# First full kernel: cross-attention plus routed and shared expert FFN on five engines with hand-placed semaphores

A Trainium2 kernel in raw Bass, reviewed for correctness before it was run.

## The reference

~~~python
import numpy as np
import jax
import jax.numpy as jnp
def _softmax(x, axis=-1):
    return jax.nn.softmax(x, axis=axis)
def _gelu(x):
    return jax.nn.gelu(x, approximate=True)
def _silu(x):
    return jax.nn.silu(x)
def _sigmoid(x):
    return jax.nn.sigmoid(x)
def _layernorm(x, axis=-1, eps=1e-05):
    m = jnp.mean(x, axis=axis, keepdims=True)
    v = jnp.var(x, axis=axis, keepdims=True)
    return (x - m) / jnp.sqrt(v + eps)
def _scatter_add(tgt, idx, src, axis=0):
    return tgt.at[idx].add(src)
def _segment_sum(src, seg, n):
    return jax.ops.segment_sum(src, seg, n)
kernel_name = 'mk_xattn_ffn_d1_seqx_r8_ed7b4d'
def setup_inputs(seed: int=0):
    np.random.seed(seed)
    _w = jnp.asarray
    def _rec_inputs():
        import jax
        import jax.numpy as jnp
        _rk = jax.random.key(seed)
        x = -0.0002928 + 1 * jax.random.normal(jax.random.fold_in(_rk, 1), (2, 512, 128), jnp.float32)
        _lenS = 512 - jax.random.randint(jax.random.fold_in(_rk, 7), (2,), 0, max(1, 512 // 4) + 1, jnp.int32)
        _lenS2 = 32 - jax.random.randint(jax.random.fold_in(_rk, 8), (2,), 0, max(1, 32 // 4) + 1, jnp.int32)
        _ctx_1024P = jax.random.normal(jax.random.fold_in(_rk, 11), (2, 16, 128), jnp.float32)
        _ctx_1024c = jax.random.dirichlet(jax.random.fold_in(_rk, 511), 0.3 * jnp.ones((16,), jnp.float32), (2, 32))
        _ctx_1024t = jnp.einsum('bsk,bkd->bsd', _ctx_1024c, _ctx_1024P)
        _ctx_1024t = _ctx_1024t * jax.lax.rsqrt(jnp.mean(jnp.square(_ctx_1024t)) + 1e-12) * 0.953939
        ctx_1024 = -1.39393e-06 + 0.999914 * (_ctx_1024t + 0.3 * jax.random.normal(jax.random.fold_in(_rk, 611), (2, 32, 128), jnp.float32))
        return (x, ctx_1024)
    x, ctx_1024 = _rec_inputs()
    def _L0_xattn_setup():
        import jax, jax.numpy as jnp
        import numpy as np
        N_HEADS = 16
        HIDDEN = 128
        HEAD = HIDDEN // N_HEADS
        key = jax.random.key(seed)
        ks = jax.random.split(key, 11)
        B, S, H = (2, 256, HIDDEN)
        s = 1.0 / np.sqrt(H)
        return {'query': jax.random.normal(ks[0], (B, S, H), jnp.float32), 'key': jax.random.normal(ks[1], (B, S, H), jnp.float32), 'value': jax.random.normal(ks[2], (B, S, H), jnp.float32), 'Wq': jax.random.normal(ks[3], (H, H), jnp.float32) * s, 'bq': jnp.zeros((H,), jnp.float32), 'Wk': jax.random.normal(ks[4], (H, H), jnp.float32) * s, 'bk': jnp.zeros((H,), jnp.float32), 'Wv': jax.random.normal(ks[5], (H, H), jnp.float32) * s, 'bv': jnp.zeros((H,), jnp.float32), 'Wo': jax.random.normal(ks[6], (H, H), jnp.float32) * s, 'bo': jnp.zeros((H,), jnp.float32)}
    _L0_xattn_all = _L0_xattn_setup()
    _L0_xattn_in = {k: v for k, v in _L0_xattn_all.items() if k in ('Wq', 'bq', 'Wk', 'bk', 'Wv', 'bv', 'Wo', 'bo')}
    del _L0_xattn_all
    def _L0_ffn_setup():
        import jax, jax.numpy as jnp
        import numpy as np
        H = 128
        I = 64
        E = 32
        TOP_K = 6
        N_GROUP = 8
        TOPK_GROUP = 4
        SCALE = 2.5
        N_SHARED = 2
        SI = I * N_SHARED
        B, S = (2, 128)
        key = jax.random.key(seed)
        ks = jax.random.split(key, 8)
        x = jax.random.normal(ks[0], (B, S, H), jnp.float32)
        gate_weight = jax.random.normal(ks[1], (E, H), jnp.float32) * 0.02
        e_score_correction_bias = jax.random.normal(ks[2], (E,), jnp.float32) * 0.01
        experts_gate_up = jax.random.normal(ks[3], (E, 2 * I, H), jnp.float32) * 0.02
        experts_down = jax.random.normal(ks[4], (E, H, I), jnp.float32) * 0.02
        shared_gate_w = jax.random.normal(ks[5], (SI, H), jnp.float32) * 0.02
        shared_up_w = jax.random.normal(ks[6], (SI, H), jnp.float32) * 0.02
        shared_down_w = jax.random.normal(ks[7], (H, SI), jnp.float32) * 0.02
        return {'x': x, 'gate_weight': gate_weight, 'e_score_correction_bias': e_score_correction_bias, 'experts_gate_up': experts_gate_up, 'experts_down': experts_down, 'shared_gate_w': shared_gate_w, 'shared_up_w': shared_up_w, 'shared_down_w': shared_down_w}
    _L0_ffn_all = _L0_ffn_setup()
    _L0_ffn_in = {k: v for k, v in _L0_ffn_all.items() if k in ('gate_weight', 'e_score_correction_bias', 'experts_gate_up', 'experts_down', 'shared_gate_w', 'shared_up_w', 'shared_down_w')}
    del _L0_ffn_all
    return {'x': x, 'ctx_1024': ctx_1024, 'L0_xattn_Wq': _L0_xattn_in['Wq'], 'L0_xattn_bq': _L0_xattn_in['bq'], 'L0_xattn_Wk': _L0_xattn_in['Wk'], 'L0_xattn_bk': _L0_xattn_in['bk'], 'L0_xattn_Wv': _L0_xattn_in['Wv'], 'L0_xattn_bv': _L0_xattn_in['bv'], 'L0_xattn_Wo': _L0_xattn_in['Wo'], 'L0_xattn_bo': _L0_xattn_in['bo'], 'L0_ffn_gate_weight': _L0_ffn_in['gate_weight'], 'L0_ffn_e_score_correction_bias': _L0_ffn_in['e_score_correction_bias'], 'L0_ffn_experts_gate_up': _L0_ffn_in['experts_gate_up'], 'L0_ffn_experts_down': _L0_ffn_in['experts_down'], 'L0_ffn_shared_gate_w': _L0_ffn_in['shared_gate_w'], 'L0_ffn_shared_up_w': _L0_ffn_in['shared_up_w'], 'L0_ffn_shared_down_w': _L0_ffn_in['shared_down_w']}
def reference(x, ctx_1024, L0_xattn_Wq, L0_xattn_bq, L0_xattn_Wk, L0_xattn_bk, L0_xattn_Wv, L0_xattn_bv, L0_xattn_Wo, L0_xattn_bo, L0_ffn_gate_weight, L0_ffn_e_score_correction_bias, L0_ffn_experts_gate_up, L0_ffn_experts_down, L0_ffn_shared_gate_w, L0_ffn_shared_up_w, L0_ffn_shared_down_w):
    import jax
    import jax.numpy as jnp
    def _L0_xattn_ref(query, key, value, Wq, bq, Wk, bk, Wv, bv, Wo, bo):
        import jax, jax.numpy as jnp
        import numpy as np
        N_HEADS = 16
        HIDDEN = 128
        HEAD = HIDDEN // N_HEADS
        B, Sq, H = query.shape
        Sk = key.shape[1]
        q = (query @ Wq + bq).reshape(B, Sq, N_HEADS, HEAD).transpose(0, 2, 1, 3)
        k = (key @ Wk + bk).reshape(B, Sk, N_HEADS, HEAD).transpose(0, 2, 1, 3)
        v = (value @ Wv + bv).reshape(B, Sk, N_HEADS, HEAD).transpose(0, 2, 1, 3)
        scores = jnp.einsum('bhqd,bhkd->bhqk', q, k) / np.sqrt(HEAD).astype(np.float32)
        attn = jax.nn.softmax(scores, axis=-1)
        out = jnp.einsum('bhqk,bhkd->bhqd', attn, v)
        out = out.transpose(0, 2, 1, 3).reshape(B, Sq, H)
        return out @ Wo + bo
    def _L0_ffn_ref(x, gate_weight, e_score_correction_bias, experts_gate_up, experts_down, shared_gate_w, shared_up_w, shared_down_w):
        import jax, jax.numpy as jnp
        import numpy as np
        H = 128
        I = 64
        E = 32
        TOP_K = 6
        N_GROUP = 8
        TOPK_GROUP = 4
        SCALE = 2.5
        N_SHARED = 2
        SI = I * N_SHARED
        B, S = (2, 128)
        b, s, h = x.shape
        xf = x.reshape(-1, h)
        T = xf.shape[0]
        logits = xf.astype(jnp.float32) @ gate_weight.astype(jnp.float32).T
        scores = jax.nn.sigmoid(logits)
        sfc = scores + e_score_correction_bias[None, :]
        gs = E // N_GROUP
        group_scores = sfc.reshape(T, N_GROUP, gs).max(axis=-1)
        _, gidx = jax.lax.top_k(group_scores, TOPK_GROUP)
        gmask = jnp.zeros((T, N_GROUP), bool).at[jnp.arange(T)[:, None], gidx].set(True)
        smask = jnp.repeat(gmask, gs, axis=1)
        masked = jnp.where(smask, sfc, 0.0)
        _, topk_idx = jax.lax.top_k(masked, TOP_K)
        tw = jnp.take_along_axis(scores, topk_idx, axis=1)
        tw = tw / (tw.sum(-1, keepdims=True) + 1e-20)
        tw = (tw * SCALE).astype(xf.dtype)
        combine = jnp.zeros((T, E), xf.dtype).at[jnp.arange(T)[:, None], topk_idx].add(tw)
        def expert_step(acc, inp):
            gu, dn, c = inp
            g = xf @ gu[:I].T
            u = xf @ gu[I:].T
            o = jax.nn.silu(g) * u @ dn.T
            return (acc + c[:, None] * o, None)
        routed, _ = jax.lax.scan(expert_step, jnp.zeros_like(xf), (experts_gate_up, experts_down, combine.T))
        sh = jax.nn.silu(xf @ shared_gate_w.T) * (xf @ shared_up_w.T)
        shared_out = sh @ shared_down_w.T
        return (routed + shared_out).reshape(b, s, h)
    x = x + _L0_xattn_ref(_layernorm(x, axis=-1), ctx_1024, ctx_1024, L0_xattn_Wq, L0_xattn_bq, L0_xattn_Wk, L0_xattn_bk, L0_xattn_Wv, L0_xattn_bv, L0_xattn_Wo, L0_xattn_bo)
    x = x + _L0_ffn_ref(_layernorm(x, axis=-1), L0_ffn_gate_weight, L0_ffn_e_score_correction_bias, L0_ffn_experts_gate_up, L0_ffn_experts_down, L0_ffn_shared_gate_w, L0_ffn_shared_up_w, L0_ffn_shared_down_w)
    return x
_drawn_inputs = setup_inputs
def setup_inputs(seed=0):
    import zlib
    import numpy as np
    out = dict(_drawn_inputs(seed))
    spreads = {'L0_xattn_bq': (0.0, 0.299),
     'L0_xattn_bk': (0.0, 0.8),
     'L0_xattn_bv': (0.0, 0.1),
     'L0_xattn_bo': (0.0, 0.1)}
    factors = {'L0_ffn_gate_weight': 8.0,
     'L0_ffn_e_score_correction_bias': 8.0,
     'L0_ffn_experts_gate_up': 8.0,
     'L0_ffn_experts_down': 8.0,
     'L0_ffn_shared_gate_w': 8.0,
     'L0_ffn_shared_up_w': 8.0,
     'L0_ffn_shared_down_w': 8.0}
    for name, (base, spread) in spreads.items():
        noise = np.random.default_rng([zlib.crc32(name.encode()), seed]).standard_normal(out[name].shape)
        drawn = base * np.exp(spread * noise) if base else spread * noise
        out[name] = jnp.asarray(drawn.astype(out[name].dtype))
    for name, factor in factors.items():
        out[name] = (out[name] * factor).astype(out[name].dtype)
    return out
~~~

## The kernel

A first version; none has passed the check yet.

The kernel computes layernorm, 16-head cross-attention over 32 context keys, a second layernorm, group-limited top-6 routing and the gated expert FFN for 1024 tokens. Matmul operands are mostly split into float32r high and low parts, so that three fast products stand in for one fp32 product. Experts run in pairs, with the shared expert as pair 0 and weights double-buffered in two slots. Both batch rows accumulate in banks 0 and 1 across all 17 pairs and leave transposed.

~~~python
from contextlib import ExitStack
import concourse.bass as bass
from concourse import mybir
F32 = mybir.dt.float32
F32R = mybir.dt.float32r
BF16 = mybir.dt.bfloat16
ALU = mybir.AluOpType
ACT = mybir.ActivationFunctionType
AXIS_X = mybir.AxisListType.X
P = 128
B = 2
SEQ = 512
TPB = SEQ // P
T = B * SEQ
HEADS, HD, KEYS = 16, 8, 32
HPG = P // KEYS
HG = HEADS // HPG
VE_W = HPG * HD + HPG
EXPERTS, GROUPS, TOP_GROUPS, TOP_K = 32, 8, 4, 6
EPG = EXPERTS // GROUPS
ROUTE_SCALE = 2.5
INTER = 64
PAIRS = EXPERTS // 2
W_GU, W_D = 2 * P, P
W_PAIR = W_GU + W_D
LOOPS = (PAIRS - 2) // 2
PARTS = 3
EPS = 1e-5
SENTINEL = -3.0e38
TAKEN = 3.0e38
SMALL = [("ctx4T", B * P), ("wk", P), ("wv", P), ("wq", P), ("wo", P), ("bq", 1), ("bk", 1),
         ("bv", P), ("bo", P), ("gate", EXPERTS), ("ebias", EXPERTS)]
def columns(names):
    at, where = 0, {}
    for name, n in names:
        where[name] = (at, at + n)
        at += n
    return where, at
SMALL_AT, SMALL_W = columns(SMALL)
def xattn_moe(nc, x_tok, small_in, weights_in, out_t):
    ctx = ExitStack()
    with ctx:
        def sb(name, shape, dt=F32):
            return ctx.enter_context(nc.sbuf_tensor(name, shape, dt))
        def sem(name):
            return ctx.enter_context(nc.semaphore(name))
        x = sb("x", [P, T])
        small = sb("small", [P, SMALL_W])
        raw_w = sb("raw_w", [P, (PAIRS + 1) * W_PAIR])
        def part(name):
            return small[:, SMALL_AT[name][0]:SMALL_AT[name][1]]
        ident = sb("ident", [P, P])
        ident_bf = sb("ident_bf", [P, P], BF16)
        head_of_row = sb("head_of_row", [P, HEADS])
        local_head = sb("local_head", [P, HPG, HD])
        neg_pick = sb("neg_pick", [HEADS, HG, P])
        neg_pick_r = sb("neg_pick_r", [HEADS, HG, P], F32R)
        pick = sb("pick", [PARTS * EXPERTS, PAIRS * P], BF16)
        k_t = sb("k_t", [P, B * KEYS])
        k_hi = sb("k_hi", [P, B * KEYS], F32R)
        k_lo = sb("k_lo", [P, B * KEYS])
        kblk_hi = sb("kblk_hi", [P, B, HEADS, KEYS], F32R)
        kblk_lo = sb("kblk_lo", [P, B, HEADS, KEYS], F32R)
        v_rep = sb("v_rep", [P, B, P])
        v_ext = sb("v_ext", [P, B, HG, VE_W])
        wq_hi = sb("wq_hi", [P, P], F32R)
        wq_lo = sb("wq_lo", [P, P], F32R)
        stats = sb("stats", [P, B * TPB, 6])
        mv = sb("mv", [P, B * TPB, 2])
        var_e = sb("var_e", [P, B * TPB])
        rs_a = sb("rs_a", [P, B * TPB])
        rs_b = sb("rs_b", [P, B * TPB])
        rs_c = sb("rs_c", [P, B * TPB])
        rstd = sb("rstd", [P, B * TPB])
        xn = sb("xn", [P, T])
        xb = sb("xb", [P, T])
        xn_hi = sb("xn_hi", [P, T], F32R)
        xn_lo = sb("xn_lo", [P, T], F32R)
        q_hi = sb("q_hi", [P, T], F32R)
        q_lo = sb("q_lo", [P, T], F32R)
        smax = sb("smax", [P, B * TPB, HEADS])
        smax_t = sb("smax_t", [HEADS, T], F32R)
        probs = sb("probs", [P, B, HG, SEQ])
        rden = sb("rden", [P, B * TPB, HG, HPG])
        att = sb("att", [P, T])
        att_t = sb("att_t", [P, T])
        y = sb("y", [P, T])
        stats2 = sb("stats2", [P, B * TPB, 6])
        mv2 = sb("mv2", [P, B * TPB, 2])
        rstd2 = sb("rstd2", [P, B * TPB])
        yn = sb("yn", [P, T])
        yn_hi = sb("yn_hi", [P, T], F32R)
        yn_lo = sb("yn_lo", [P, T], F32R)
        gate_hi = sb("gate_hi", [P, EXPERTS], F32R)
        gate_lo = sb("gate_lo", [P, EXPERTS], F32R)
        exp_l = sb("exp_l", [P, B, TPB, EXPERTS])
        exp_1 = sb("exp_1", [P, B, TPB, EXPERTS])
        score = sb("score", [P, B, TPB, EXPERTS])
        sfc = sb("sfc", [P, B, TPB, EXPERTS])
        g_pad = GROUPS + TOP_GROUPS
        e_pad = EXPERTS + 8 - TOP_K
        g_max = sb("g_max", [P, B, TPB, g_pad])
        g_top = sb("g_top", [P, B, TPB, 8])
        g_mark = sb("g_mark", [P, B, TPB, g_pad])
        g_sel = sb("g_sel", [P, B, TPB, GROUPS])
        masked = sb("masked", [P, B, TPB, e_pad])
        e_top = sb("e_top", [P, B, TPB, 8])
        e_mark = sb("e_mark", [P, B, TPB, e_pad])
        chosen = sb("chosen", [P, B, TPB, EXPERTS])
        ch_sum = sb("ch_sum", [P, B, TPB])
        ch_sc = sb("ch_sc", [P, B, TPB])
        ch_rec = sb("ch_rec", [P, B, TPB])
        comb = sb("comb", [P, B, TPB, EXPERTS])
        comb_r1 = sb("comb_r1", [P, B, TPB, EXPERTS])
        comb_r2 = sb("comb_r2", [P, B, TPB, EXPERTS])
        comb3 = sb("comb3", [P, B, TPB, PARTS, EXPERTS], BF16)
        comb_t = sb("comb_t", [PARTS * EXPERTS, T], BF16)
        w_hi = [sb(f"w_hi{s}", [P, W_PAIR], F32R) for s in range(2)]
        w_lo = [sb(f"w_lo{s}", [P, W_PAIR], F32R) for s in range(2)]
        act_g = [sb(f"act_g{b}", [P, SEQ]) for b in range(B)]
        gu = [sb(f"gu{b}", [P, SEQ]) for b in range(B)]
        h = [sb(f"h{b}", [P, SEQ]) for b in range(B)]
        h_hi = [sb(f"h_hi{b}", [P, SEQ], F32R) for b in range(B)]
        h_lo = [sb(f"h_lo{b}", [P, SEQ], F32R) for b in range(B)]
        result = sb("result", [P, T])
        bank = [ctx.enter_context(nc.psum_tensor(f"bank{i}", [P, SEQ], F32)) for i in range(8)]
        kv_ps = bank[6]
        x_in = [sem(f"x_in{b}") for b in range(B)]
        small_in_s = sem("small_in")
        w_in = sem("w_in")
        out_done = sem("out_done")
        consts = sem("consts")
        pool_step = sem("pool_step")
        kblk_ready = sem("kblk_ready")
        vext_ready = sem("vext_ready")
        h_lo_ready = sem("h_lo_ready")
        act_step = sem("act_step")
        ln_exp = sem("ln_exp")
        xn_hi_ready = sem("xn_hi_ready")
        q_hi_ready = sem("q_hi_ready")
        probs_ready = sem("probs_ready")
        att_t_ready = sem("att_t_ready")
        yn_hi_ready = sem("yn_hi_ready")
        exp_l_ready = sem("exp_l_ready")
        comb_t_ready = sem("comb_t_ready")
        silu_ready = sem("silu_ready")
        h_hi_ready = sem("h_hi_ready")
        gu_hi_ready = sem("gu_hi_ready")
        d_hi_ready = sem("d_hi_ready")
        vec_step = sem("vec_step")
        kv_read = sem("kv_read")
        small_hi_ready = sem("small_hi_ready")
        var_ready = sem("var_ready")
        xn_ready = sem("xn_ready")
        xn_lo_ready = sem("xn_lo_ready")
        q_lo_ready = sem("q_lo_ready")
        smax_ready = sem("smax_ready")
        smax_t_ready = sem("smax_t_ready")
        att_ready = sem("att_ready")
        y_ready = sem("y_ready")
        yn_ready = sem("yn_ready")
        yn_lo_ready = sem("yn_lo_ready")
        comb3_ready = sem("comb3_ready")
        gu_ready = sem("gu_ready")
        h_ready = sem("h_ready")
        gu_lo_ready = sem("gu_lo_ready")
        d_lo_ready = sem("d_lo_ready")
        result_ready = sem("result_ready")
        kv_done = sem("kv_done")
        xn_t_done = sem("xn_t_done")
        q_done = sem("q_done")
        score_done = sem("score_done")
        smax_t_done = sem("smax_t_done")
        score_t_done = sem("score_t_done")
        av_done = sem("av_done")
        att_t_done = sem("att_t_done")
        proj_done = sem("proj_done")
        yn_t_done = sem("yn_t_done")
        logits_done = sem("logits_done")
        comb_t_done = sem("comb_t_done")
        gate_done = sem("gate_done")
        up_done = sem("up_done")
        spread_done = sem("spread_done")
        down_done = sem("down_done")
        def tile_of(tensor, b, t, w=P):
            i = b * TPB + t
            return tensor[:, i * w:(i + 1) * w]
        def row(tensor, b):
            return tensor[:, b * SEQ:(b + 1) * SEQ]
        block = ctx.enter_context(nc.Block())
        @block.sync
        def _(sp):
            for b in range(B):
                sp.dma_start(row(x, b), x_tok[:, b * SEQ:(b + 1) * SEQ]).then_inc(x_in[b], 16)
            cuts = [0, 3, 8, 13, PAIRS + 1]
            for lo, hi in zip(cuts, cuts[1:]):
                sp.dma_start(raw_w[:, lo * W_PAIR:hi * W_PAIR],
                             weights_in[:, lo * W_PAIR:hi * W_PAIR]).then_inc(w_in, 16)
            for b in range(B):
                sp.wait_ge(result_ready, b + 1)
                sp.dma_start(out_t[:, b * SEQ:(b + 1) * SEQ], row(result, b)).then_inc(out_done, 16)
            sp.wait_ge(out_done, 16 * B)
        @block.gpsimd
        def _(pool):
            steps = [0]
            def step(ins):
                steps[0] += 1
                ins.then_inc(pool_step, 1)
                pool.wait_ge(pool_step, steps[0])
            step(nc.gpsimd.memset(ident[:], 0.0))
            nc.gpsimd.affine_select(out=ident[:], in_=ident[:], compare_op=ALU.not_equal, fill=1.0, base=0,
                                    pattern=[[-1, P]], channel_multiplier=1).then_inc(consts, 1)
            step(nc.gpsimd.memset(head_of_row[:], 1.0))
            step(nc.gpsimd.affine_select(out=head_of_row[:], in_=head_of_row[:], compare_op=ALU.is_ge, fill=0.0,
                                         base=0, pattern=[[-HD, HEADS]], channel_multiplier=1))
            step(nc.gpsimd.affine_select(out=head_of_row[:], in_=head_of_row[:], compare_op=ALU.is_ge, fill=0.0,
                                         base=HD - 1, pattern=[[HD, HEADS]], channel_multiplier=-1))
            step(nc.gpsimd.memset(local_head[:], 1.0))
            step(nc.gpsimd.affine_select(out=local_head[:], in_=local_head[:], compare_op=ALU.is_ge, fill=0.0,
                                         base=0, pattern=[[-KEYS, HPG], [0, HD]], channel_multiplier=1))
            step(nc.gpsimd.affine_select(out=local_head[:], in_=local_head[:], compare_op=ALU.is_ge, fill=0.0,
                                         base=KEYS - 1, pattern=[[KEYS, HPG], [0, HD]], channel_multiplier=-1))
            pool.wait_ge(kv_read, 1)
            for b in range(B):
                for part_k, blk in ((k_hi[:].bitcast(F32), kblk_hi), (k_lo[:], kblk_lo)):
                    keys = part_k[:, b * KEYS:(b + 1) * KEYS].unsqueeze(1).broadcast_to([P, HEADS, KEYS])
                    heads = head_of_row[:].unsqueeze(2).broadcast_to([P, HEADS, KEYS])
                    nc.gpsimd.tensor_tensor(blk[:, b], keys, heads, ALU.mult).then_inc(kblk_ready, 1)
            pool.wait_ge(kv_read, 2)
            for b in range(B):
                mask = local_head[:].rearrange("p h d -> p (h d)").unsqueeze(1).broadcast_to([P, HG, HPG * HD])
                nc.gpsimd.tensor_tensor(v_ext[:, b, :, 0:HPG * HD],
                                        v_rep[:, b].rearrange("p (g c) -> p g c", g=HG), mask,
                                        ALU.mult).then_inc(vext_ready, 1)
                for g in range(HG):
                    nc.gpsimd.tensor_copy(v_ext[:, b, g, HPG * HD:VE_W],
                                          local_head[:, :, 0]).then_inc(vext_ready, 1)
            step(nc.gpsimd.memset(neg_pick[:], -1.0))
            step(nc.gpsimd.affine_select(out=neg_pick[:], in_=neg_pick[:].rearrange("p g (h k) -> p g h k", h=HPG),
                                         compare_op=ALU.is_equal, fill=0.0, base=0,
                                         pattern=[[-HPG, HG], [-1, HPG], [0, KEYS]], channel_multiplier=1))
            nc.gpsimd.tensor_copy(neg_pick_r[:], neg_pick[:]).then_inc(consts, 1)
            for b in range(B):
                pool.wait_ge(small_in_s, 16)
                pool.wait_ge(x_in[b], 16)
                nc.gpsimd.tensor_tensor(row(xb, b).rearrange("p (t f) -> p t f", t=TPB),
                                        row(x, b).rearrange("p (t f) -> p t f", t=TPB),
                                        part("bo").unsqueeze(1).broadcast_to([P, TPB, P]),
                                        ALU.add).then_inc(consts, 1)
            nc.gpsimd.tensor_copy(ident_bf[:], ident[:]).then_inc(consts, 1)
            step(nc.gpsimd.memset(pick[:], 0.0))
            for k in range(PARTS):
                step(nc.gpsimd.affine_select(out=pick[:], in_=pick[:], compare_op=ALU.not_equal, fill=1.0,
                                             base=-k * EXPERTS, pattern=[[-2, PAIRS], [-1, 2], [0, INTER]],
                                             channel_multiplier=1))
            step(nc.gpsimd.memset(g_max[:], SENTINEL))
            nc.gpsimd.memset(masked[:], SENTINEL).then_inc(consts, 1)
            def low_part(pair, b):
                pool.wait_ge(h_hi_ready, 2 * pair + b + 1)
                nc.gpsimd.tensor_tensor(h_lo[b][:], h[b][:], h_hi[b][:].bitcast(F32),
                                        ALU.subtract).then_inc(h_lo_ready, 1)
            low_part(0, 0)
            low_part(0, 1)
            with pool.Fori(0, PAIRS // 2) as it:
                for s in range(2):
                    for b in range(B):
                        low_part(it * 2 + (1 + s), b)
        @block.scalar
        def _(act):
            act.dma_start(small[:], small_in[:, :]).then_inc(small_in_s, 16)
            steps = [0]
            def step(ins):
                steps[0] += 1
                ins.then_inc(act_step, 1)
                act.wait_ge(act_step, steps[0])
            def inverse_root(n, b):
                v = slice(b * TPB, (b + 1) * TPB)
                act.wait_ge(var_ready, n)
                step(nc.scalar.activation(rs_b[:, v], var_e[:, v], ACT.Ln))
                nc.scalar.activation(rs_a[:, v], rs_b[:, v], ACT.Exp, scale=-0.5).then_inc(ln_exp, 1)
            for b in range(B):
                inverse_root(b + 1, b)
            for b in range(B):
                act.wait_ge(xn_t_done, b + 1)
                nc.scalar.activation(row(xn_hi, b), bank[b][:], ACT.Copy).then_inc(xn_hi_ready, 1)
            for b in range(B):
                act.wait_ge(q_done, b + 1)
                nc.scalar.activation(row(q_hi, b), bank[2 + b][:], ACT.Identity,
                                     bias=part("bq")).then_inc(q_hi_ready, 1)
            for b in range(B):
                for g in range(HG):
                    act.wait_ge(score_t_done, b * HG + g + 1)
                    nc.scalar.activation(probs[:, b, g], bank[4 + g][:], ACT.Exp).then_inc(probs_ready, 1)
            for b in range(B):
                act.wait_ge(att_t_done, b + 1)
                nc.scalar.activation(row(att_t, b), bank[2 + b][:], ACT.Copy).then_inc(att_t_ready, 1)
                inverse_root(B + b + 1, b)
            for b in range(B):
                act.wait_ge(yn_t_done, b + 1)
                nc.scalar.activation(row(yn_hi, b), bank[2 + b][:], ACT.Copy).then_inc(yn_hi_ready, 1)
                act.wait_ge(logits_done, b + 1)
                nc.scalar.activation(exp_l[:, b].rearrange("p t e -> p (t e)"), bank[6 + b][:, 0:TPB * EXPERTS],
                                     ACT.Exp, scale=-1.0).then_inc(exp_l_ready, 1)
            def silu(pair, b, first=False):
                act.wait_ge(gate_done, 2 * pair + b + 1)
                if not first:
                    act.wait_ge(gu_ready, 2 * pair + b - 1)
                nc.scalar.activation(act_g[b][:], bank[2 + b][:], ACT.Silu).then_inc(silu_ready, 1)
            def high_part(pair, b, first=False):
                act.wait_ge(h_ready, 2 * pair + b + 1)
                if not first:
                    act.wait_ge(down_done, 2 * pair + b - 1)
                nc.scalar.activation(h_hi[b][:], h[b][:], ACT.Copy).then_inc(h_hi_ready, 1)
            def weights_high(pair, slot, at, n, ready):
                nc.scalar.activation(w_hi[slot][:, at:at + n], raw_w[:, bass.ds(pair * W_PAIR + at, n)],
                                     ACT.Copy).then_inc(ready, 1)
            act.wait_ge(w_in, 16)
            weights_high(0, 0, 0, W_GU, gu_hi_ready)
            weights_high(0, 0, W_GU, W_D, d_hi_ready)
            weights_high(1, 1, 0, W_GU, gu_hi_ready)
            silu(0, 0, first=True)
            silu(0, 1, first=True)
            high_part(0, 0, first=True)
            for b in range(B):
                act.wait_ge(comb_t_done, b + 1)
                nc.scalar.activation(row(comb_t, b), bank[6 + b][:].bitcast(BF16)[0:PARTS * EXPERTS, SEQ:2 * SEQ],
                                     ACT.Copy).then_inc(comb_t_ready, 1)
            act.wait_ge(w_in, 16 * 4)
            def pair_steps(pair, slot, last=False):
                if not last:
                    act.wait_ge(up_done, 2 * pair)
                    weights_high(pair + 1, 1 - slot, 0, W_GU, gu_hi_ready)
                silu(pair, 0)
                act.wait_ge(h_ready, 2 * pair)
                nc.scalar.activation(h_hi[1][:], h[1][:], ACT.Copy).then_inc(h_hi_ready, 1)
                silu(pair, 1)
                weights_high(pair, slot, W_GU, W_D, d_hi_ready)
                high_part(pair, 0)
            with act.Fori(0, LOOPS) as it:
                for s in range(2):
                    pair_steps(it * 2 + (1 + s), 1 - s)
            pair_steps(PAIRS - 1, 1)
            pair_steps(PAIRS, 0, last=True)
            high_part(PAIRS, 1)
            act.wait_ge(down_done, 2 * PAIRS + 1)
            nc.scalar.activation(row(result, 0), bank[0][:], ACT.Copy).then_inc(result_ready, 1)
        @block.vector
        def _(dve):
            steps = [0]
            def mark(ins):
                steps[0] += 1
                ins.then_inc(vec_step, 1)
            def settle():
                dve.wait_ge(vec_step, steps[0])
            def step(ins):
                mark(ins)
                settle()
            def moments(src, st, out, b):
                for t in range(TPB):
                    mark(nc.vector.bn_stats(st[:, b * TPB + t], tile_of(src, b, t)))
                settle()
                for t in range(TPB):
                    mark(nc.vector.bn_aggr(out[:, b * TPB + t], st[:, b * TPB + t]))
                settle()
                v = slice(b * TPB, (b + 1) * TPB)
                nc.vector.tensor_scalar(var_e[:, v], out[:, v, 1], EPS, None, ALU.add).then_inc(var_ready, 1)
            def normalise(src, m, r, out, b, n, ready):
                v = slice(b * TPB, (b + 1) * TPB)
                dve.wait_ge(ln_exp, n)
                step(nc.vector.tensor_tensor(rs_b[:, v], rs_a[:, v], rs_a[:, v], ALU.mult))
                step(nc.vector.scalar_tensor_tensor(rs_c[:, v], rs_b[:, v], -0.5, var_e[:, v], ALU.mult, ALU.mult))
                step(nc.vector.scalar_tensor_tensor(r[:, v], rs_c[:, v], 1.5, rs_a[:, v], ALU.add, ALU.mult))
                for t in range(TPB):
                    i = b * TPB + t
                    nc.vector.tensor_scalar(tile_of(out, b, t), tile_of(src, b, t), m[:, i, 0:1], r[:, i:i + 1],
                                            ALU.subtract, ALU.mult).then_inc(ready, 1)
            for b in range(B):
                dve.wait_ge(x_in[b], 16)
                moments(x, stats, mv, b)
                if b == 0:
                    dve.wait_ge(small_in_s, 16)
                    mark(nc.vector.tensor_copy(wq_hi[:], part("wq")))
                    mark(nc.vector.tensor_copy(gate_hi[:], part("gate")))
                    settle()
                    nc.vector.tensor_tensor(wq_lo[:], part("wq"), wq_hi[:].bitcast(F32),
                                            ALU.subtract).then_inc(small_hi_ready, 1)
                    nc.vector.tensor_tensor(gate_lo[:], part("gate"), gate_hi[:].bitcast(F32),
                                            ALU.subtract).then_inc(small_hi_ready, 1)
                    dve.wait_ge(kv_done, 1)
                    step(nc.vector.tensor_scalar(k_t[:], kv_ps[:, 0:B * KEYS], part("bk"), HD ** -0.5,
                                                 ALU.add, ALU.mult))
                    step(nc.vector.tensor_copy(k_hi[:], k_t[:]))
                    nc.vector.tensor_tensor(k_lo[:], k_t[:], k_hi[:].bitcast(F32), ALU.subtract).then_inc(kv_read, 1)
                    nc.vector.tensor_tensor(v_rep[:], kv_ps[:, P:P + B * P].rearrange("p (b f) -> p b f", b=B),
                                            part("bv").unsqueeze(1).broadcast_to([P, B, P]),
                                            ALU.add).then_inc(kv_read, 1)
                normalise(x, mv, rstd, xn, b, b + 1, xn_ready)
            for b in range(B):
                dve.wait_ge(xn_hi_ready, b + 1)
                nc.vector.tensor_tensor(row(xn_lo, b), bank[b][:], row(xn_hi, b).bitcast(F32),
                                        ALU.subtract).then_inc(xn_lo_ready, 1)
            for b in range(B):
                dve.wait_ge(q_hi_ready, b + 1)
                nc.vector.scalar_tensor_tensor(row(q_lo, b), bank[2 + b][:], part("bq"), row(q_hi, b).bitcast(F32),
                                               ALU.add, ALU.subtract).then_inc(q_lo_ready, 1)
            for b in range(B):
                for t in range(TPB):
                    i = b * TPB + t
                    dve.wait_ge(score_done, i + 1)
                    nc.vector.tensor_reduce(out=smax[:, i], in_=bank[4 + t][:].rearrange("p (h k) -> p h k", k=KEYS),
                                            op=ALU.max, axis=AXIS_X).then_inc(smax_ready, 1)
                dve.wait_ge(smax_t_done, b + 1)
                nc.vector.tensor_copy(row(smax_t, b), bank[b][0:HEADS, :]).then_inc(smax_t_ready, 1)
            for b in range(B):
                for half, where in ((0, bank[2 + b]), (1, bank[b])):
                    i = b * TPB + 2 * half
                    dve.wait_ge(av_done, b * 2 + half + 1)
                    sums = where[:, 0:2 * HG * VE_W].rearrange("p (g c) -> p g c", c=VE_W)
                    dens = rden[:, i:i + 2].rearrange("p t g h -> p (t g) h")
                    step(nc.vector.reciprocal(dens, sums[:, :, HPG * HD:VE_W]))
                    nc.vector.tensor_tensor(
                        att[:, i * P:(i + 2) * P].rearrange("p (g h d) -> p g h d", h=HPG, d=HD),
                        sums[:, :, 0:HPG * HD].rearrange("p g (h d) -> p g h d", d=HD),
                        dens.unsqueeze(3).broadcast_to([P, 2 * HG, HPG, HD]), ALU.mult).then_inc(att_ready, 1)
            for b in range(B):
                dve.wait_ge(proj_done, b + 1)
                dve.wait_ge(consts, 4)
                nc.vector.tensor_tensor(row(y, b), bank[b][:], row(xb, b), ALU.add).then_inc(y_ready, 1)
                dve.wait_ge(y_ready, b + 1)
                moments(y, stats2, mv2, b)
                normalise(y, mv2, rstd2, yn, b, B + b + 1, yn_ready)
            def low_yn(b):
                dve.wait_ge(yn_hi_ready, b + 1)
                nc.vector.tensor_tensor(row(yn_lo, b), bank[2 + b][:], row(yn_hi, b).bitcast(F32),
                                        ALU.subtract).then_inc(yn_lo_ready, 1)
            def route(b):
                flat = "p t e -> p (t e)"
                dve.wait_ge(exp_l_ready, b + 1)
                step(nc.vector.tensor_scalar(exp_1[:, b], exp_l[:, b], 1.0, None, ALU.add))
                step(nc.vector.reciprocal(score[:, b], exp_1[:, b]))
                step(nc.vector.tensor_tensor(sfc[:, b], score[:, b],
                                             part("ebias").unsqueeze(1).broadcast_to([P, TPB, EXPERTS]), ALU.add))
                step(nc.vector.tensor_reduce(out=g_max[:, b, :, 0:GROUPS],
                                             in_=sfc[:, b].rearrange("p t (g e) -> p t g e", e=EPG),
                                             op=ALU.max, axis=AXIS_X))
                for t in range(TPB):
                    mark(nc.vector.max(g_top[:, b, t], g_max[:, b, t, 0:GROUPS]))
                settle()
                step(nc.vector.memset(g_top[:, b, :, TOP_GROUPS:8], SENTINEL))
                for t in range(TPB):
                    mark(nc.vector.match_replace(out=g_mark[:, b, t], in_to_replace=g_top[:, b, t],
                                                 in_values=g_max[:, b, t], imm_value=TAKEN))
                settle()
                step(nc.vector.tensor_scalar(g_sel[:, b], g_mark[:, b, :, 0:GROUPS], TAKEN, None, ALU.is_equal))
                step(nc.vector.tensor_tensor(
                    masked[:, b, :, 0:EXPERTS].rearrange("p t (g e) -> p t g e", e=EPG),
                    sfc[:, b].rearrange("p t (g e) -> p t g e", e=EPG),
                    g_sel[:, b].unsqueeze(3).broadcast_to([P, TPB, GROUPS, EPG]), ALU.mult))
                for t in range(TPB):
                    mark(nc.vector.max(e_top[:, b, t], masked[:, b, t, 0:EXPERTS]))
                settle()
                step(nc.vector.memset(e_top[:, b, :, TOP_K:8], SENTINEL))
                for t in range(TPB):
                    mark(nc.vector.match_replace(out=e_mark[:, b, t], in_to_replace=e_top[:, b, t],
                                                 in_values=masked[:, b, t], imm_value=TAKEN))
                settle()
                step(nc.vector.scalar_tensor_tensor(chosen[:, b], e_mark[:, b, :, 0:EXPERTS], TAKEN, score[:, b],
                                                    ALU.is_equal, ALU.mult))
                step(nc.vector.tensor_reduce(out=ch_sum[:, b], in_=chosen[:, b], op=ALU.add, axis=AXIS_X))
                step(nc.vector.tensor_scalar(ch_sc[:, b], ch_sum[:, b], 1e-20, 1.0 / ROUTE_SCALE, ALU.add, ALU.mult))
                step(nc.vector.reciprocal(ch_rec[:, b], ch_sc[:, b]))
                step(nc.vector.tensor_tensor(comb[:, b], chosen[:, b],
                                             ch_rec[:, b].unsqueeze(2).broadcast_to([P, TPB, EXPERTS]), ALU.mult))
                step(nc.vector.tensor_copy(comb3[:, b, :, 0], comb[:, b]))
                step(nc.vector.tensor_tensor(comb_r1[:, b], comb[:, b], comb3[:, b, :, 0], ALU.subtract))
                step(nc.vector.tensor_copy(comb3[:, b, :, 1], comb_r1[:, b]))
                step(nc.vector.tensor_tensor(comb_r2[:, b], comb_r1[:, b], comb3[:, b, :, 1], ALU.subtract))
                nc.vector.tensor_copy(comb3[:, b, :, 2], comb_r2[:, b]).then_inc(comb3_ready, 1)
            def weights_low(pair, slot, at, n, ready, hi_ready):
                dve.wait_ge(hi_ready, pair + 1)
                nc.vector.tensor_tensor(w_lo[slot][:, at:at + n], raw_w[:, bass.ds(pair * W_PAIR + at, n)],
                                        w_hi[slot][:, at:at + n].bitcast(F32), ALU.subtract).then_inc(ready, 1)
            def gated(pair, b, first=False):
                dve.wait_ge(silu_ready, 2 * pair + b + 1)
                dve.wait_ge(up_done, 2 * pair + b + 1)
                if not first:
                    dve.wait_ge(h_ready, 2 * pair + b - 1)
                nc.vector.tensor_tensor(gu[b][:], bank[4 + b][:], act_g[b][:], ALU.mult).then_inc(gu_ready, 1)
            def weighted(pair, b):
                dve.wait_ge(spread_done, 2 * pair + b - 1)
                dve.wait_ge(gu_ready, 2 * pair + b + 1)
                dve.wait_ge(h_lo_ready, 2 * pair + b - 1)
                nc.vector.tensor_tensor(h[b][:], bank[6 + b][:], gu[b][:], ALU.mult).then_inc(h_ready, 1)
            low_yn(0)
            low_yn(1)
            dve.wait_ge(w_in, 16)
            weights_low(0, 0, 0, W_GU, gu_lo_ready, gu_hi_ready)
            weights_low(0, 0, W_GU, W_D, d_lo_ready, d_hi_ready)
            weights_low(1, 1, 0, W_GU, gu_lo_ready, gu_hi_ready)
            dve.wait_ge(consts, 6)
            for b in range(B):
                route(b)
            for b in range(B):
                gated(0, b, first=True)
                dve.wait_ge(gu_ready, b + 1)
                nc.vector.tensor_copy(h[b][:], gu[b][:]).then_inc(h_ready, 1)
            dve.wait_ge(w_in, 16 * 4)
            def pair_steps(pair, slot, last=False):
                if not last:
                    weights_low(pair + 1, 1 - slot, 0, W_GU, gu_lo_ready, gu_hi_ready)
                gated(pair, 0)
                weighted(pair, 0)
                gated(pair, 1)
                weights_low(pair, slot, W_GU, W_D, d_lo_ready, d_hi_ready)
                weighted(pair, 1)
            with dve.Fori(0, LOOPS) as it:
                for s in range(2):
                    pair_steps(it * 2 + (1 + s), 1 - s)
            pair_steps(PAIRS - 1, 1)
            pair_steps(PAIRS, 0, last=True)
            dve.wait_ge(down_done, 2 * PAIRS + 2)
            nc.vector.tensor_copy(row(result, 1), bank[1][:]).then_inc(result_ready, 1)
        @block.tensor
        def _(pe):
            def wide(out, pairs, start=True, stop=True):
                for n, (lhs_t, rhs) in enumerate(pairs):
                    last = nc.tensor.matmul(out, lhs_t, rhs, start=start and n == 0,
                                            stop=stop and n == len(pairs) - 1)
                return last
            pe.wait_ge(small_in_s, 16)
            ctx_t = part("ctx4T").rearrange("p (b r k) -> p b r k", b=B, r=HPG)
            nc.tensor.matmul(kv_ps[:, 0:B * KEYS], part("wk"), ctx_t[:, :, 0, :], start=True, stop=True)
            for b in range(B):
                last = nc.tensor.matmul(kv_ps[:, P + b * P:P + (b + 1) * P], part("ctx4T")[:, b * P:(b + 1) * P],
                                        part("wv"), start=True, stop=True)
            last.then_inc(kv_done, 1)
            for b in range(B):
                for t in range(TPB):
                    pe.wait_ge(xn_ready, b * TPB + t + 1)
                    if b == 0 and t == 0:
                        pe.wait_ge(consts, 1)
                    last = nc.tensor.transpose(bank[b][:, t * P:(t + 1) * P], tile_of(xn, b, t), ident[:])
                last.then_inc(xn_t_done, 1)
            pe.wait_ge(small_hi_ready, 1)
            for b in range(B):
                pe.wait_ge(xn_hi_ready, b + 1)
                pe.wait_ge(xn_lo_ready, b + 1)
                wide(bank[2 + b][:], [(wq_hi[:], row(xn_hi, b)), (wq_hi[:], row(xn_lo, b)),
                                      (wq_lo[:], row(xn_hi, b))]).then_inc(q_done, 1)
            pe.wait_ge(kblk_ready, 4)
            pe.wait_ge(consts, 2)
            for b in range(B):
                for t in range(TPB):
                    if b == 0:
                        pe.wait_ge(q_hi_ready, 1)
                    else:
                        pe.wait_ge(q_hi_ready, 2)
                        pe.wait_ge(probs_ready, (b - 1) * HG + t + 1)
                    nc.tensor.matmul(bank[4 + t][:], tile_of(q_hi, b, t),
                                     kblk_hi[:, b].rearrange("p h k -> p (h k)"),
                                     start=True, stop=True).then_inc(score_done, 1)
                for t in range(TPB):
                    i = b * TPB + t
                    pe.wait_ge(smax_ready, i + 1)
                    if t == 0:
                        pe.wait_ge(xn_lo_ready, b + 1)
                    last = nc.tensor.transpose(bank[b][0:HEADS, t * P:(t + 1) * P], smax[:, i], ident[:])
                last.then_inc(smax_t_done, 1)
                pe.wait_ge(q_lo_ready, b + 1)
                pe.wait_ge(smax_t_ready, b + 1)
                for g in range(HG):
                    hs = slice(g * HPG, (g + 1) * HPG)
                    k_h = kblk_hi[:, b, hs].rearrange("p h k -> p (h k)")
                    k_l = kblk_lo[:, b, hs].rearrange("p h k -> p (h k)")
                    wide(bank[4 + g][:], [(k_h, row(q_hi, b)), (k_h, row(q_lo, b)), (k_l, row(q_hi, b)),
                                          (neg_pick_r[:, g], row(smax_t, b))]).then_inc(score_t_done, 1)
            pe.wait_ge(vext_ready, B * (1 + HG))
            for b in range(B):
                for half, where in ((0, bank[2 + b]), (1, bank[b])):
                    for t2 in range(2):
                        t = 2 * half + t2
                        for g in range(HG):
                            pe.wait_ge(probs_ready, b * HG + g + 1)
                            at = (t2 * HG + g) * VE_W
                            last = nc.tensor.matmul(where[:, at:at + VE_W], probs[:, b, g, t * P:(t + 1) * P],
                                                    v_ext[:, b, g], start=True, stop=True)
                    last.then_inc(av_done, 1)
            for b in range(B):
                pe.wait_ge(att_ready, 2 * b + 2)
                for t in range(TPB):
                    last = nc.tensor.transpose(bank[2 + b][:, t * P:(t + 1) * P], tile_of(att, b, t), ident[:])
                last.then_inc(att_t_done, 1)
            for b in range(B):
                pe.wait_ge(att_t_ready, b + 1)
                for t in range(TPB):
                    last = nc.tensor.matmul(bank[b][:, t * P:(t + 1) * P], tile_of(att_t, b, t), part("wo"),
                                            start=True, stop=True)
                last.then_inc(proj_done, 1)
            for b in range(B):
                for t in range(TPB):
                    pe.wait_ge(yn_ready, b * TPB + t + 1)
                    last = nc.tensor.transpose(bank[2 + b][:, t * P:(t + 1) * P], tile_of(yn, b, t), ident[:])
                last.then_inc(yn_t_done, 1)
            pe.wait_ge(small_hi_ready, 2)
            for b in range(B):
                pe.wait_ge(yn_hi_ready, b + 1)
                pe.wait_ge(yn_lo_ready, b + 1)
                for t in range(TPB):
                    out = bank[6 + b][:, t * EXPERTS:(t + 1) * EXPERTS]
                    last = wide(out, [(tile_of(yn_hi, b, t), gate_hi[:]), (tile_of(yn_hi, b, t), gate_lo[:]),
                                      (tile_of(yn_lo, b, t), gate_hi[:])])
                last.then_inc(logits_done, 1)
            def gate_up(pair, b, slot):
                g, u = slice(0, P), slice(P, W_GU)
                for where, w, done in ((bank[2 + b], g, gate_done), (bank[4 + b], u, up_done)):
                    if done is gate_done:
                        waits = silu_ready
                    else:
                        waits = gu_ready
                    if not (isinstance(pair, int) and pair == 0):
                        pe.wait_ge(waits, 2 * pair + b - 1)
                    wide(where[:], [(w_hi[slot][:, w], row(yn_hi, b)), (w_hi[slot][:, w], row(yn_lo, b)),
                                    (w_lo[slot][:, w], row(yn_hi, b))]).then_inc(done, 1)
            def spread(pair, b):
                pe.wait_ge(h_ready, 2 * pair + b - 1)
                nc.tensor.matmul(bank[6 + b][:], pick[:, bass.ds((pair - 1) * P, P)], row(comb_t, b),
                                 start=True, stop=True).then_inc(spread_done, 1)
            def down(pair, b, slot, start=False, stop=False):
                pe.wait_ge(h_lo_ready, 2 * pair + b + 1)
                w = slice(W_GU, W_PAIR)
                wide(bank[b][:], [(w_hi[slot][:, w], h_hi[b][:]), (w_hi[slot][:, w], h_lo[b][:]),
                                  (w_lo[slot][:, w], h_hi[b][:])], start=start, stop=stop).then_inc(down_done, 1)
            pe.wait_ge(gu_lo_ready, 1)
            for b in range(B):
                gate_up(0, b, 0)
            for b in range(B):
                pe.wait_ge(comb3_ready, b + 1)
                if b == 0:
                    pe.wait_ge(consts, 5)
                for t in range(TPB):
                    last = nc.tensor.transpose(
                        bank[6 + b][:].bitcast(BF16)[0:PARTS * EXPERTS, SEQ + t * P:SEQ + (t + 1) * P],
                        comb3[:, b, t].rearrange("p k e -> p (k e)"), ident_bf[:])
                last.then_inc(comb_t_done, 1)
            def pair_steps(pair, slot, first=False):
                pe.wait_ge(gu_lo_ready, pair + 1)
                for b in range(B):
                    gate_up(pair, b, slot)
                    if first:
                        pe.wait_ge(comb_t_ready, b + 1)
                    spread(pair, b)
                    if b == 0:
                        pe.wait_ge(d_lo_ready, pair)
                    down(pair - 1, b, 1 - slot, start=first)
                    if first:
                        for t in range(TPB):
                            nc.tensor.matmul(bank[b][:, t * P:(t + 1) * P], tile_of(y, b, t), ident[:],
                                             start=False, stop=False)
            pe.wait_ge(consts, 6)
            pair_steps(1, 1, first=True)
            pair_steps(2, 0)
            with pe.Fori(1, LOOPS) as it:
                for s in range(2):
                    pair_steps(it * 2 + (1 + s), 1 - s)
            pair_steps(PAIRS - 1, 1)
            pair_steps(PAIRS, 0)
            pe.wait_ge(d_lo_ready, PAIRS + 1)
            for b in range(B):
                down(PAIRS, b, 0, stop=True)
def kernel(**inputs):
    import numpy as _np
    import concourse.bacc as _bacc
    from concourse import mybir as _mybir
    from concourse.bass_utils import run_bass_kernel_spmd as _run
    a = {k.removeprefix("L0_"): _np.asarray(v) for k, v in inputs.items()}
    x_tok = a["x"].reshape(B * TPB, P, P).transpose(1, 0, 2).reshape(P, T)
    ctx_t = a["ctx_1024"].transpose(2, 0, 1)
    over = lambda v: _np.broadcast_to(v[None, :], (P, v.shape[0]))
    small = {
        "ctx4T": _np.broadcast_to(ctx_t[:, :, None, :], (P, B, HPG, KEYS)).reshape(P, B * P),
        "wk": a["xattn_Wk"], "wv": a["xattn_Wv"], "wq": a["xattn_Wq"], "wo": a["xattn_Wo"],
        "bq": a["xattn_bq"][:, None], "bk": a["xattn_bk"][:, None],
        "bv": over(a["xattn_bv"]), "bo": over(a["xattn_bo"]),
        "gate": a["ffn_gate_weight"].T, "ebias": over(a["ffn_e_score_correction_bias"]),
    }
    gu = a["ffn_experts_gate_up"].reshape(PAIRS, 2, 2, INTER, P).transpose(4, 0, 2, 1, 3).reshape(P, PAIRS, W_GU)
    down = a["ffn_experts_down"].transpose(0, 2, 1).reshape(PAIRS, P, P).transpose(1, 0, 2)
    shared = _np.concatenate([a["ffn_shared_gate_w"].T, a["ffn_shared_up_w"].T, a["ffn_shared_down_w"].T], axis=1)
    weights = _np.concatenate([shared, _np.concatenate([gu, down], axis=2).reshape(P, PAIRS * W_PAIR)], axis=1)
    arrays = {
        "x_tok": x_tok,
        "small": _np.concatenate([small[name] for name, _ in SMALL], axis=1),
        "weights": weights,
    }
    arrays = {k: _np.ascontiguousarray(v) for k, v in arrays.items()}
    nc = _bacc.Bacc("TRN2", target_bir_lowering=False, num_devices=1)
    aps = [nc.dram_tensor(f"{k}_dram", v.shape, _mybir.dt.from_np(v.dtype), kind="ExternalInput").ap()
           for k, v in arrays.items()]
    out_t = nc.dram_tensor("out_t_dram", (P, T), _mybir.dt.float32, kind="ExternalOutput").ap()
    xattn_moe(nc, *aps, out_t)
    r = _run(nc, [{f"{k}_dram": v for k, v in arrays.items()}], core_ids=[0])
    return r.results[0]["out_t_dram"].T.reshape(B, SEQ, P)
~~~

## The check

The check is the build for the chip, then a run in the instruction-level simulator with its race detector on. The run must end, and the outputs must be finite and agree with the reference within bounds. The ways it can end:

A. it passes
B. a data race: two accesses to the same memory (SBUF, PSUM or DRAM) that nothing orders, a PSUM bank conflict among them
C. a semaphore race: a wait that different increments can meet, or an increment or clear that is not ordered with a wait and can change what the wait sees
D. deadlock or hang: instructions wait on each other for ever, whether the build finds the cycle, the simulator stops, or the run times out
E. NaN or inf turns up in an output or on the way
F. wrong values: finite, but they differ from the reference by more than the check allows
G. a read of memory that was never written or still holds another tile's data, or an access out of bounds
H. the build refuses the kernel: no space, an operand or instruction that the hardware rules do not allow, or a check of the builder such as low-precision accumulation
I. the chip stops the program with an error

## The review, before the run

**Semaphores with more than one source.** For almost every semaphore a threshold names one definite set of increments. For two it does not.

- `result_ready` is raised by ScalarE after `row(result, 0)` and by VectorE after `row(result, 1)`. Sync does `sp.wait_ge(result_ready, b + 1)` and then stores row `b`. ScalarE's copy follows `down_done >= 2 * PAIRS + 1` and VectorE's follows `2 * PAIRS + 2`. Nothing orders ScalarE's completion before VectorE's increment, so either can bring the value to 1. If VectorE's comes first, row 0 is stored while ScalarE may still be writing it. ScalarE has a head start in likely timing, but no dependency guarantees it.
- `w_in` takes 16 from each of four weight DMAs that Sync issues back to back. ScalarE and VectorE wait for 16 before reading pairs 0 and 1, meaning the first chunk. The Trainium skill's "DMA: Bandwidth & Descriptors" page says DMAs on one queue do not complete in FIFO order, and that increments of a later one can fill an earlier one's count. The later wait for `16 * 4` is sound. `x_in` has one semaphore per transfer and `out_done` waits for the total, so both are sound.

**Expert loop counts.** ScalarE and VectorE cover pairs 1–14 in seven trips and then 15 and 16. TensorE does 1 and 2, then 3–14, then 15 and 16. GpSimd does 0, then 1–16. `gate_done`, `up_done`, `h_ready`, `h_hi_ready`, `h_lo_ready` and `down_done` all number (pair, b) as 2·pair+b+1, and `spread_done` is 2·pair+b−1. The waits match. The last `down` gives 34.

**Reuse in the loop.** The `h_hi[1]` write in ScalarE's `pair_steps` has no `down_done` wait. The preceding `silu(pair, 0)` waits for `gate_done >= 2*pair+1`, which TensorE issues after `down(pair-2, 1)`, so the overwrite is safe. The same wait covers the down half of `w_hi[slot]`. `weights_high(pair+1)` waits for `up_done >= 2*pair`, the last read of that slot's gate/up half. `h[b]` is guarded by `h_lo_ready`, `gu[b]` by `h_ready` and `act_g[b]` by `gu_ready`.

**Deadlock.** `down(pair-1, 1)` needs `h_hi[1]`, which needs only gate(pair, 0) and `h_ready` 2·pair. Both come earlier in TensorE's order. ScalarE's `inverse_root(3, 0)` between the two `att_t` copies needs only projection 0. No cycle found.

**PSUM.** Bank 6 holds K/V and is rewritten by scores. The chain `q_hi_ready`, `xn_ready` places that after VectorE's `v_rep` read. Banks 4–7 are reused after `smax_ready` or `probs_ready` and, in the expert loop, banks 4 and 5 after `gu_ready`; banks 2 and 3 are reused after `q_lo_ready`, `att_ready`, `att_t_ready`, `yn_lo_ready` and `silu_ready`, and banks 6 and 7 after `comb3_ready`, `comb_t_ready` or `h_ready`. Only the first `down` into banks 0 and 1 starts a group, and the residual `y` matmuls add with `start=False`.

**Same-engine dependencies.** Read-after-write on VectorE goes through `step`, `settle` or an explicit wait. GpSimd's read of `ident` for `ident_bf` follows many completed steps.

**Layouts and numerics.** `head_of_row`, `local_head`, `neg_pick` and `pick` select the right rows. The host packing of gate, up and down weights matches `W_GU` and `W_D`. The rounded `smax_t` cancels in softmax. Padding gives 12 and 34 columns, so sentinels consume padding in `match_replace`. `g_max` and `masked` are filled before `consts` reaches 6. Three bf16 parts retain the routing weight.

**Build.** SBUF use is about 170 KiB per partition. The 4-D input against a 3-D output in the `neg_pick` select, and the 3-D moving operand of the K matmul, keep equal element counts. They leave a small doubt.

The least trusted place is `result_ready`, followed by the first wait on `w_in`. Both are waits that different increments can meet.

A 0.15, B 0.08, C 0.62, D 0.03, E 0.01, F 0.03, G 0.01, H 0.06, I 0.01.

Forecast: C

## The result

The version failed with a semaphore race.

~~~text
SemaphoreRace: DVE (I-512) waits for semaphore $103 w_in >= 16, which can be met by SP (I-54) (incremented it to 16) and also by SP (I-57) (incremented it to 64): on hardware the wait may pass after either.
~~~

## The repair

A later version passed the same check. Against the failing version:

~~~diff
--- before.py
+++ after.py
@@ -25,6 +25,7 @@
 W_PAIR = W_GU + W_D
 LOOPS = (PAIRS - 2) // 2
 PARTS = 3
+W_CUTS = [0, 3, 8, 13, PAIRS + 1]
 EPS = 1e-5
 SENTINEL = -3.0e38
 TAKEN = 3.0e38
@@ -127,7 +128,7 @@
         kv_ps = bank[6]
         x_in = [sem(f"x_in{b}") for b in range(B)]
         small_in_s = sem("small_in")
-        w_in = sem("w_in")
+        w_in = [sem(f"w_in{n}") for n in range(len(W_CUTS) - 1)]
         out_done = sem("out_done")
         consts = sem("consts")
         pool_step = sem("pool_step")
@@ -165,7 +166,7 @@
         h_ready = sem("h_ready")
         gu_lo_ready = sem("gu_lo_ready")
         d_lo_ready = sem("d_lo_ready")
-        result_ready = sem("result_ready")
+        result_ready = [sem(f"result_ready{b}") for b in range(B)]
         kv_done = sem("kv_done")
         xn_t_done = sem("xn_t_done")
         q_done = sem("q_done")
@@ -192,12 +193,11 @@
         def _(sp):
             for b in range(B):
                 sp.dma_start(row(x, b), x_tok[:, b * SEQ:(b + 1) * SEQ]).then_inc(x_in[b], 16)
-            cuts = [0, 3, 8, 13, PAIRS + 1]
-            for lo, hi in zip(cuts, cuts[1:]):
+            for n, (lo, hi) in enumerate(zip(W_CUTS, W_CUTS[1:])):
                 sp.dma_start(raw_w[:, lo * W_PAIR:hi * W_PAIR],
-                             weights_in[:, lo * W_PAIR:hi * W_PAIR]).then_inc(w_in, 16)
-            for b in range(B):
-                sp.wait_ge(result_ready, b + 1)
+                             weights_in[:, lo * W_PAIR:hi * W_PAIR]).then_inc(w_in[n], 16)
+            for b in range(B):
+                sp.wait_ge(result_ready[b], 1)
                 sp.dma_start(out_t[:, b * SEQ:(b + 1) * SEQ], row(result, b)).then_inc(out_done, 16)
             sp.wait_ge(out_done, 16 * B)
         @block.gpsimd
@@ -314,7 +314,7 @@
             def weights_high(pair, slot, at, n, ready):
                 nc.scalar.activation(w_hi[slot][:, at:at + n], raw_w[:, bass.ds(pair * W_PAIR + at, n)],
                                      ACT.Copy).then_inc(ready, 1)
-            act.wait_ge(w_in, 16)
+            act.wait_ge(w_in[0], 16)
             weights_high(0, 0, 0, W_GU, gu_hi_ready)
             weights_high(0, 0, W_GU, W_D, d_hi_ready)
             weights_high(1, 1, 0, W_GU, gu_hi_ready)
@@ -325,7 +325,8 @@
                 act.wait_ge(comb_t_done, b + 1)
                 nc.scalar.activation(row(comb_t, b), bank[6 + b][:].bitcast(BF16)[0:PARTS * EXPERTS, SEQ:2 * SEQ],
                                      ACT.Copy).then_inc(comb_t_ready, 1)
-            act.wait_ge(w_in, 16 * 4)
+            for arrived in w_in[1:]:
+                act.wait_ge(arrived, 16)
             def pair_steps(pair, slot, last=False):
                 if not last:
                     act.wait_ge(up_done, 2 * pair)
@@ -343,7 +344,7 @@
             pair_steps(PAIRS, 0, last=True)
             high_part(PAIRS, 1)
             act.wait_ge(down_done, 2 * PAIRS + 1)
-            nc.scalar.activation(row(result, 0), bank[0][:], ACT.Copy).then_inc(result_ready, 1)
+            nc.scalar.activation(row(result, 0), bank[0][:], ACT.Copy).then_inc(result_ready[0], 1)
         @block.vector
         def _(dve):
             steps = [0]
@@ -493,7 +494,7 @@
                 nc.vector.tensor_tensor(h[b][:], bank[6 + b][:], gu[b][:], ALU.mult).then_inc(h_ready, 1)
             low_yn(0)
             low_yn(1)
-            dve.wait_ge(w_in, 16)
+            dve.wait_ge(w_in[0], 16)
             weights_low(0, 0, 0, W_GU, gu_lo_ready, gu_hi_ready)
             weights_low(0, 0, W_GU, W_D, d_lo_ready, d_hi_ready)
             weights_low(1, 1, 0, W_GU, gu_lo_ready, gu_hi_ready)
@@ -504,7 +505,8 @@
                 gated(0, b, first=True)
                 dve.wait_ge(gu_ready, b + 1)
                 nc.vector.tensor_copy(h[b][:], gu[b][:]).then_inc(h_ready, 1)
-            dve.wait_ge(w_in, 16 * 4)
+            for arrived in w_in[1:]:
+                dve.wait_ge(arrived, 16)
             def pair_steps(pair, slot, last=False):
                 if not last:
                     weights_low(pair + 1, 1 - slot, 0, W_GU, gu_lo_ready, gu_hi_ready)
@@ -519,7 +521,7 @@
             pair_steps(PAIRS - 1, 1)
             pair_steps(PAIRS, 0, last=True)
             dve.wait_ge(down_done, 2 * PAIRS + 2)
-            nc.vector.tensor_copy(row(result, 1), bank[1][:]).then_inc(result_ready, 1)
+            nc.vector.tensor_copy(row(result, 1), bank[1][:]).then_inc(result_ready[1], 1)
         @block.tensor
         def _(pe):
             def wide(out, pairs, start=True, stop=True):
~~~

## Which parts matter

Each of these was run through the same check:

- only the part of the repair at lines 28 to 28 (from `EPS = 1e-5`) of the failing version: failed with a semaphore race, as before

## Why

**The lines.** Sync issues four weight loads in a loop over `cuts = [0, 3, 8, 13, PAIRS + 1]`. Each ends in `.then_inc(w_in, 16)`, on one semaphore, and Sync waits for none of them before it issues the next. VectorE then runs `dve.wait_ge(w_in, 16)` and goes on to `weights_low` for pairs 0 and 1. The wait is meant to say that the first chunk, columns 0 to `3 * W_PAIR`, has landed.

**The arithmetic.** Four loads of 16 bring `w_in` to 64. The message shows this: SP (I-54) incremented it to 16 and SP (I-57) incremented it to 64. The four consecutive numbers I-54 to I-57 fit the four trips of the loop, so I-57 is most likely the last chunk.

In the simulated order I-54 came first. Nothing in the program forces that order, because the loads are in flight together. Had increments of later loads arrived before the last of I-54's, together with some of I-54's they could have met `>= 16` with part of the first chunk still missing. Sixteen therefore counts arrivals without saying whose they are.

ScalarE has the same wait, `act.wait_ge(w_in, 16)`, before its first `weights_high`. `weights_low` also waits for `gu_hi_ready` from ScalarE. That does not help, since ScalarE's own start rests on the same ambiguous 16. The message names only the VectorE wait.

The later `wait_ge(w_in, 16 * 4)` on both engines is sound: 64 is the total, so only all four loads together can reach it.

**What removes it.** The repair makes `w_in` a list with one semaphore per load, sends each load's 16 to `w_in[n]`, and waits on `w_in[0]` for the first chunk. The wait for 64 becomes `for arrived in w_in[1:]`, with 16 on each. Each threshold is now the full count of the only load that raises that semaphore. This cures the fault: a passing wait means that chunk has landed, and no ordering between loads is assumed.

**What does not.** `W_CUTS` holds the same numbers as the old `cuts`, moved to module level so that the list length can be taken from it. The run of that part alone failed with a semaphore race as before.

The `result_ready` lines have nothing to do with the message printed. They address another wait of the same kind. ScalarE and VectorE each raise `result_ready` by 1, and `sp.wait_ge(result_ready, b + 1)`, a wait for 1 in the first trip, can be met by either. ScalarE waits for `down_done` 33 and VectorE for 34, but nothing makes ScalarE's copy finish before VectorE's. VectorE's increment could release the store of row 0 while ScalarE is still writing it.

**What is not settled.** No run repaired `w_in` alone or `result_ready` alone. By the code, splitting `w_in` removes the reported race (not run on its own). Whether the check would then have stopped at `result_ready` is not shown; the passing version has both changes.

## On a chip

Yes, it could do harm: the Trainium skill's "DMA: Bandwidth & Descriptors" page says each load's 16 is made of separate increments from engines that finish independently, and reports stale partitions on trn2 when two loads in flight shared a semaphore. With 14 engines through the first chunk, one through the first two and one through none, `w_in` already reads 16 while that last engine's partitions of `raw_w` are old, and the weight split would use them. No run on a chip is shown for this kernel.

## The review in hindsight

The review forecast C and was right. The deciding step was listing every semaphore with more than one source and asking whether a different increment could meet its wait. It set `w_in` at 16 apart from `w_in` at `16 * 4` and from `out_done`; the tool reported the first of these, and the passing version keeps `out_done` as it was.

One arguable point is the ranking. It calls `result_ready` "The least trusted place" and puts the first wait on `w_in` second, while the tool reported `w_in`. The code gave some reason for the other order: four unordered increments of 16 face a wait for 16 on two engines near the start of the expert phase, whereas the `result_ready` increments come at the end and in a likely order. The `result_ready` reasoning follows from the code, but no run above confirms that the check objects to it.

## What to carry to other kernels

When several loads in flight raise one semaphore, a wait for less than their total does not say which of them have landed; a wait for the first load's share can be met by another's. Give each load that is waited for separately its own semaphore, as `x_in` already did here. For every wait, add up all increments that can arrive by then and ask whether some other subset reaches the threshold, and do the same where two engines raise one semaphore.
